# A change to a kernel

A Trainium2 kernel in raw Bass. Each change is traced through the code before it is run; then its result is given, and at the end why.

## The inputs

From the reference program:

~~~python
kernel_name = 'mk_recurrent_d1_jaxref_r8_36ad3b'
~~~

The reference program's inputs, by name, type and shape:

~~~text
L0_attn_X: float32 [2, 1024, 256]
L0_attn_S_n: float32 [2, 256]
L0_attn_W_Q: float32 [256, 256]
L0_attn_hh_b: float32 [256]
L0_attn_gn_weight: float32 [256]
L0_attn_gn_bias: float32 [256]
L0_ffn_Wr: float32 [32, 256]
L0_ffn_br: float32 [32]
L0_ffn_W1: float32 [32, 128, 256]
L0_ffn_W2: float32 [32, 256, 128]
L0_ffn_Ws1: float32 [256, 256]
L0_ffn_Ws2: float32 [256, 256]
~~~

## The kernel

This version passes the check below. Parts that the changes do not touch are left out, as marked.

~~~python
import numpy as np
import concourse.bass as bass
from concourse import mybir
from contextlib import ExitStack
ALU = mybir.AluOpType
ACT = mybir.ActivationFunctionType
AX = mybir.AxisListType
PE_ONLY = [mybir.EngineType.PE]
F32 = mybir.dt.float32
F16 = mybir.dt.float16
I32 = mybir.dt.int32
P = 128
B, T, D = 2, 1024, 256
KC = D // P
E, M = 32, 128
SH = 256
NS = SH // M
N = NS + E
G, EG = 8, E // 8
KG, K = 4, 6
NT = B * T // P
J = 4
NCH = NT // J
CH = J * P
NG, GW = 32, 8
ROPE = 64
WCOLS = 2 * D
WOFF = 2 * WCOLS
DENSE = (4, 2, 0, 0)
BLOCKS = [c for c in range(NCH) if DENSE[c]]
dense_tiles = lambda c: range(c * J, c * J + DENSE[c])
routed_tiles = lambda c: range(c * J + DENSE[c], (c + 1) * J)
ROUTED = [j for c in range(NCH) for j in routed_tiles(c)]
NR = len(ROUTED)
ROUTED_CHUNKS = [c for c in range(NCH) if len(routed_tiles(c))]
seeds_of = lambda b: slice(E * sum(DENSE[c] for c in BLOCKS[:b]), E * sum(DENSE[c] for c in BLOCKS[:b + 1]))
first_routed = lambda c: sum(len(routed_tiles(i)) for i in range(c))
PAIRS = NT // 2
TILES = (K * P * NR + E * (P - 1)) // P
GROUPS = (TILES + J - 1) // J
tiles_of = lambda g: range(g * J, min((g + 1) * J, TILES))
WSTEP = 2
WSTEPS = N // WSTEP
WRING = 6
POOL_STEPS = 8
SCALED = 4
XRING = 8
# ... lines 48 to 55 stand in the diff
W_SCALE = 64.0
WQ_SCALE = 256.0
WR_SCALE = 64.0
SCALE = 2.5
# ... lines 60 to 63 left out
HALF = 4
# ... lines 65 to 77 left out
def build(nc, x, wts, wr, br, wq, hh_b, gn, cos, sin, consts, out, xtab, ytab, gtab):
    with ExitStack() as ctx:
        def sb(name, shape, dt=F32):
            return ctx.enter_context(nc.sbuf_tensor(name, shape, dt))
        def bank(name, shape, dt=F32):
            return ctx.enter_context(nc.psum_tensor(name, shape, dt))
        def sem(name):
            return ctx.enter_context(nc.semaphore(name))
        xs = sb("xs", [P, NT, D])
        xn16 = sb("xn16", [P, NT, 2, D], F16)
        xh = sb("xh", [P, 2, KC, NT * P], F16)
        wt = sb("wt", [P, N, 2, WCOLS], F16)
        acc = xs
# ... lines 91 to 101 stand in the diff
        iota = cst[:, 2 * P:3 * P]
        row_id = cst[:, 3 * P:3 * P + NT]
        id16 = sb("id16", [P, P], F16)
        tri16 = sb("tri16", [P, P], F16)
        incl16 = sb("incl16", [E, E], F16)
        iota6 = sb("iota6", [P, P, K], F16)
        ones16 = sb("ones16", [P, P], F16)
        wr_sb = sb("wr_sb", [P, KC, E])
        wrhi = sb("wrhi", [P, KC, E], F16)
        wrlo = sb("wrlo", [P, KC, E], F16)
# ... lines 112 to 115 left out
        wqhi = sb("wqhi", [P, KC, D], F16)
        wqlo = sb("wqlo", [P, KC, D], F16)
        hbs = sb("hbs", [P, D])
# ... lines 119 to 140 left out
        gnewt = cut(4 * ROPE + 2 * NG, HALF * 2 * NG)
        ghalf = gnewt.bitcast(I32)
        gsum = sb("gsum", [P, J, 2 * G])
        top_g = sb("top_g", [P, J, 8])
# ... lines 145 to 152 stand in the diff
        selm = sb("selm", [P, NR, E], F16)
        cnt = sb("cnt", [E, 1], I32)
        ntf = sb("ntf", [E, P], F16)
        incl = sb("incl", [E, 1])
        step_sb = sb("step_sb", [E, P], F16)
        eoff = sb("eoff", [1, P], I32)
        base_sb = sb("base_sb", [P, E])
        dest = sb("dest", [P, NR, E])
        top_s = sb("top_s", [P, NR, 8])
        slot = sb("slot", [P, NR, K], I32)
        slot_a = sb("slot_a", [P, NR, K], I32)
        slot_b = sb("slot_b", [P, NR, K], I32)
# ... lines 165 to 179 stand in the diff
        hhi = sb("hhi", [P, HRING, CH], F16)
        hlo = sb("hlo", [P, HRING, CH], F16)
        hp = bank("hp", [P, HP, CH])
        rot = bank("rot", [P, 3, 2, D])
        dp = bank("dp", [P, 2, 2, D])
        bp = bank("bp", [P, 2, D])
        flat = lambda b: rot[:, b].rearrange("p a d -> p (a d)")
        turned = lambda b: flat(b).bitcast(F16).rearrange("p (t h r) -> p t h r", t=2, r=P)
        flat_q = bp[:, :, :].rearrange("p a d -> p (a d)")
        flat_g = flat(0)
        prefix = flat(2)
        x_landed = [sem(f"x_landed{c}") for c in range(NCH)]
        consts_landed = sem("consts_landed")
        branch_landed = sem("branch_landed")
        w_landed = [sem(f"w_landed{s}") for s in range(WRING)]
        xtab_stored = sem("xtab_stored")
        gt_stored = sem("gt_stored")
# ... lines 197 to 203 stand in the diff
        split_ready = sem("split_ready")
        var_ready = sem("var_ready")
        root_ready = sem("root_ready")
# ... lines 207 to 226 left out
        eoff_ready = sem("eoff_ready")
# ... lines 228 to 233 left out
        wlo_dve = sem("wlo_dve")
# ... lines 235 to 243 left out
        shared_out = sem("shared_out")
        y_out = sem("y_out")
        y_act = sem("y_act")
        sum_done = sem("sum_done")
        sum_out = sem("sum_out")
        wq_ready = sem("wq_ready")
        wqlo_ready = sem("wqlo_ready")
        q_ready = sem("q_ready")
        hpre_ready = sem("hpre_ready")
        hh_ready = sem("hh_ready")
        hd_ready = sem("hd_ready")
        hsq_ready = sem("hsq_ready")
# ... lines 256 to 262 stand in the diff
        NU = len(UNITS)
        unit_at = {u: k for k, u in enumerate(UNITS)}
        dense_at = [k for k, u in enumerate(UNITS) if u[0] == "dense" and u[2] >= NS]
        dense_no = {k: n for n, k in enumerate(dense_at)}
        gate_loads, gate_at = [], {}
        for n, k in enumerate(dense_at):
            if DENSE[UNITS[k][1]] <= 2 and gate_loads and len(gate_loads[-1]) == 1 and UNITS[gate_loads[-1][0]][1] == UNITS[k][1]:
# ... lines 270 to 273 left out
        def width(k):
            kind, i, u = UNITS[k]
            return P * (len(tiles_of(i)) if kind == "slots" else DENSE[i] if kind == "dense" else J - DENSE[i])
        pairs_of = lambda tiles: [tiles[h:h + 2] for h in range(0, len(tiles), 2)]
        leaves = {}
        for k, (kind, i, u) in enumerate(UNITS):
# ... lines 280 to 288 left out
        y_act_before = lambda v: sum(exit_by_act(*kh) for kh in slot_exits[:v])
        shared_no = {kh: v for v, kh in enumerate(kh for kh in exits if kh not in store_no)}
        sums = [(c, h) for c in BLOCKS for h in range(len(pairs_of(dense_tiles(c))))]
        last_of = {c: unit_at[("dense", c, N - 1)] for c in BLOCKS}
# ... lines 293 to 295 left out
        MEAN_AT = lambda p: Q_AT(p) + 3
        VAR_AT = lambda p: Q_AT(p) + 4
        ROOT_AT = lambda h: VAR_AT(HALF * h + HALF - 1) + 1
# ... lines 299 to 309 stand in the diff
        for j in FINISH:
# ... lines 311 to 322 stand in the diff
        x_tile = lambda a, j: a.rearrange("n p d -> (n p) d").rearrange("(c r jj) d -> c jj r d", c=NCH, jj=J)[j // J, j % J]
        by_act = lambda k: k < EARLY or UNITS[k][0] == "slots"
        act_relus = lambda k: sum(by_act(i) for i in range(k))
        PLACED = EARLY + NR // 2
        def wait_relu(engine, k):
            if by_act(k):
# ... lines 329 to 335 stand in the diff
                engine.wait_ge(lo_dve, dve_lows(k + 1))
            else:
                engine.wait_ge(lo_pool, k + 1 - dve_lows(k + 1))
        def wait_split(engine, s):
            if s < POOL_STEPS:
                engine.wait_ge(wlo_pool, s + 1)
            else:
                engine.wait_ge(wlo_dve, s - POOL_STEPS + 1)
        def wait_y(engine, v):
            if exit_by_act(*slot_exits[v]):
                engine.wait_ge(y_act, y_act_before(v + 1))
            else:
                engine.wait_ge(y_out, v + 1 - y_act_before(v + 1))
# ... lines 349 to 359 left out
        bank_of = {use: n % 3 for n, use in enumerate(uses)}
        def wait_bank(engine, *use):
            n = use_no[use]
            if n < 3:
                engine.wait_ge(shared_out, len(shared_no))
                engine.wait_ge(gt_ready, len(BLOCKS))
            else:
                what, k, h = uses[n - 3]
                if what == "turn":
                    engine.wait_ge(xt_copied, leaves[k][h][-1] + 1)
# ... lines 370 to 372 left out
        def _(sp):
            def load_x(c):
                sp.dma_start(xs[:, c * J:(c + 1) * J, :], x[c * J:(c + 1) * J].rearrange("j p d -> p j d"))\
                  .then_inc(x_landed[c], 16)
            def load_w(s):
                if s >= WRING:
                    wait_split(sp, s - WRING)
                at = s * WSTEP * WCOLS
                sp.dma_start(wst[:, s % WRING, :, :].rearrange("p a w -> p (a w)"), wts[:, at:at + WSTEP * WCOLS])\
                  .then_inc(w_landed[s % WRING], 16)
# ... lines 383 to 391 stand in the diff
                own = gate_loads[n]
                kind, c, u = UNITS[own[0]]
                w = width(own[0])
                sp.dma_start(gate_bc[:, n % GRING, 0:len(own) * w].rearrange("p (u w) -> p u w", w=w),
                             gtab[BLOCKS.index(c), u - NS:u - NS + len(own), 0:w].partition_broadcast(P))\
                  .then_inc(g_landed[n % GRING], 16)
            def store_y(k):
                for h, own in enumerate(leaves[k]):
                    v = store_no[k, h]
                    wait_y(sp, v)
                    sp.dma_start(ytab[own[0] * P:(own[-1] + 1) * P, :].rearrange("(a p) d -> p a d", p=P),
                                 ysb[:, v % YRING, 0:len(own), :]).then_inc(y_stored[v % YRING], 16)
            def load_again(f):
                if f >= J:
                    sp.wait_ge(out_stored[f % J], 16 * (f // J))
                sp.dma_start(xn[:, f % J, :], x_tile(x, FINISH[f])).then_inc(x_again[f % J], 16)
            def store_out(f):
                sp.wait_ge(rows_ready, f + 1)
                sp.dma_start(x_tile(out, FINISH[f]), xn[:, f % J, :]).then_inc(out_stored[f % J], 16)
            W_LOADS = {EARLY: 10, EARLY + 1: 11, EARLY + 2: 12, EARLY + 3: 13, PLACED: 14, PLACED + 1: 15, PLACED + 2: 16}
            load_x(0)
            for dst, src in ((cst[:, :], consts), (wr_sb[:, :, :], wr), (br_sb[:, :], br)):
                sp.dma_start(dst, src).then_inc(consts_landed, 16)
# ... lines 415 to 418 left out
            for dst, src in ((wq_sb[:, :, :], wq), (hbs[:, :], hh_b.partition_broadcast(P)), (gn_sb[:, :], gn),
                             (cos_sb[:, :, :], cos), (sin_sb[:, :, :], sin)):
                sp.dma_start(dst, src).then_inc(branch_landed, 16)
            def store_gates(b):
                sp.wait_ge(gt_ready, b + 1)
                sp.dma_start(gtab[b, :, 0:P * DENSE[BLOCKS[b]]], gt[:, 0:P * DENSE[BLOCKS[b]]]).then_inc(gt_stored, 16)
# ... lines 425 to 429 left out
            store_gates(0)
            sp.wait_ge(gt_stored, 16)
            for n in range(GRING):
# ... lines 433 to 438 stand in the diff
                    load_gate(gate_at[k][0] + GRING)
                if k in W_LOADS:
                    load_w(W_LOADS[k])
                if k == PLACED:
                    store_gates(1)
                    sp.wait_ge(gt_stored, 16 * len(BLOCKS))
                if k == EARLY + 2 * LEAD:
                    for again in range(J):
# ... lines 447 to 453 stand in the diff
                    f += 1
            assert f == NT
            for s in range(J):
                sp.wait_ge(out_stored[s], 16 * (NT // J))
        @block.gpsimd
        def _(pool):
            def row_rstd(c):
                cols = slice(c * J, (c + 1) * J)
# ... lines 462 to 468 left out
            def scale_w(s):
                pool.wait_ge(w_landed[s % WRING], 16 * (s // WRING + 1))
                flat_w = wst[:, s % WRING, :, :].rearrange("p u w -> p (u w)")
                nc.gpsimd.tensor_scalar(flat_w, flat_w, W_SCALE, None, ALU.mult).then_inc(w_scaled, 1)
# ... lines 473 to 496 left out
            def low_h(k):
                pool.wait_ge(hi_done, k + 1)
                nc.gpsimd.tensor_tensor(hlo[:, k % HRING, 0:width(k)], hf[:, k % HP, 0:width(k)],
                                        hhi[:, k % HRING, 0:width(k)], ALU.subtract).then_inc(lo_pool, 1)
# ... lines 501 to 517 left out
            for s in range(2, POOL_STEPS):
                if s < SCALED:
                    scale_w(s)
                low_h(s)
                low_w(s)
            low_h(EARLY)
            for b in range(1, len(BLOCKS)):
                gate_root(b)
            for k in range(EARLY + 1, PLACED):
# ... lines 527 to 555 stand in the diff
                act.wait_ge(rstd_ready, c + 1)
                for j in range(c * J, (c + 1) * J):
                    if j >= J:
                        act.wait_ge(xlo_ready, j - J + 1)
                    nc.scalar.activation(xn[:, j % J, :], xs[:, j, :], ACT.Identity, scale=rstd[:, j:j + 1],
# ... lines 561 to 564 left out
            def high_x(j):
                act.wait_ge(xn_ready, j + 1)
                nc.scalar.activation(xn16[:, j, 0, :], xn[:, j % J, :], ACT.Copy).then_inc(xhi_ready, 1)
            def copy_x(c):
                for i in (2 * c, 2 * c + 1):
                    act.wait_ge(xt_ready, i + 1)
                    own = xh[:, :, :, 2 * i * P:(2 * i + 2) * P].rearrange("p h k (t r) -> p t (h k) r", t=2)
                    nc.scalar.activation(own, turned(i % 2), ACT.Copy).then_inc(xh_ready, 1)
            def tanh_z(c):
# ... lines 574 to 576 left out
                nc.scalar.activation(th[:, c % 2, :, :].rearrange("p j e -> p (j e)"), flat_q[:, 0:J * E], ACT.Tanh,
                                     scale=0.5 / WR_SCALE).then_inc(th_ready, 1)
            def high_w(s):
                act.wait_ge(w_landed[s % WRING], 16 * (s // WRING + 1))
# ... lines 581 to 589 left out
                else:
                    nc.scalar.activation(wt[:, s * WSTEP:(s + 1) * WSTEP, 0, :], wst[:, s % WRING, :, :], ACT.Copy,
                                         scale=W_SCALE).then_inc(whi_ready, 1)
# ... lines 593 to 605 left out
            def square(k):
                gated = k in dense_no
                wait_relu(act, k)
                nc.scalar.activation(hf[:, k % HP, 0:width(k)], hf[:, k % HP, 0:width(k)], ACT.Square,
                                     scale=W_SCALE ** (-0.5 if gated else -1.0))
# ... lines 611 to 614 left out
            def copy_slots(k, h):
                own = leaves[k][h]
                act.wait_ge(t_done, own[-1] + 1)
                if own[0] >= TRING:
                    act.wait_ge(l1_done, unit_at[("slots", (own[0] - TRING) // J, 0)] + 1)
                at = own[0] % TRING
                nc.scalar.activation(xt[:, at:at + len(own), :, :], turned(bank_of["turn", k, h])[:, 0:len(own), :, :], ACT.Copy)\
                  .then_inc(xt_copied, len(own))
            def leave_shared(k):
                for h, own in enumerate(leaves[k]):
                    act.wait_ge(l2_done, exit_no[k, h] + 1)
                    nc.scalar.activation(acc[:, own[0]:own[-1] + 1, :], rot[:, 1, 0:len(own), :], ACT.Copy,
                                         scale=1.0 / W_SCALE).then_inc(shared_out, 1)
            def leave_slots(k, h):
                own, v = leaves[k][h], store_no[k, h]
# ... lines 630 to 636 stand in the diff
                    nc.scalar.activation(acc[:, own[0]:own[-1] + 1, :], dp[:, h, 0:len(own), :], ACT.Copy,
                                         scale=1.0 / W_SCALE).then_inc(sum_out, 1)
# ... lines 639 to 645 stand in the diff
                    act.wait_ge(rows_ready, f - 1)
                nc.scalar.activation(tz[:, f % 2, :], acc[:, j, :], ACT.Tanh, scale=0.5).then_inc(tz_ready, 1)
            act.wait_ge(consts_landed, 16 * 3)
            nc.scalar.activation(id16[:, :], ident, ACT.Copy)
            nc.scalar.activation(brhi[:, :], br_sb[:, :], ACT.Copy, scale=WR_SCALE)
            nc.scalar.activation(wrhi[:, :, :], wr_sb[:, :, :], ACT.Copy, scale=WR_SCALE).then_inc(consts_ready, 1)
            nc.scalar.activation(tri16[:, :], cst[:, P:2 * P], ACT.Copy)
            nc.scalar.activation(incl16[:, :], cst[0:E, 3 * P + NT:3 * P + NT + E], ACT.Copy)
            nc.scalar.activation(iota6[:, :, :], iota.unsqueeze(2).broadcast_to([P, P, K]), ACT.Copy).then_inc(consts_ready, 1)
# ... lines 655 to 675 left out
            for k in range(2, EARLY):
# ... lines 677 to 680 left out
                if k == 6:
                    act.wait_ge(branch_landed, 16 * 5)
                    nc.scalar.activation(wqhi[:, :, :], wq_sb[:, :, :], ACT.Copy, scale=WQ_SCALE).then_inc(wq_ready, 1)
                if k - 2 in leaves:
                    leave_shared(k - 2)
            for k in range(EARLY, END):
# ... lines 687 to 707 left out
                for p in pairs_at(k, BIAS_AT):
                    act.wait_ge(hpre_ready, p + 1)
                    nc.scalar.activation(hh[:, :, :], hpre[:, :, :], ACT.Tanh, scale=1.0 / WQ_SCALE).then_inc(hh_ready, 1)
                for p in pairs_at(k, MEAN_AT):
                    act.wait_ge(hd_ready, p + 1)
                    nc.scalar.activation(hh[:, :, :], hd_of(p), ACT.Square).then_inc(hsq_ready, 1)
                for p in pairs_at(k, SM_AT):
                    act.wait_ge(st_ready, p + 1)
                    for ch in range(KC):
                        op = nc.scalar.activation(sm[:, p // J * 2 * J + ch * J + p % J, :],
                                                  bp[:, ch, :], ACT.Identity,
                                                  scale=gn_sb[:, ch:ch + 1], bias=gn_sb[:, 2 + ch:3 + ch])
# ... lines 720 to 728 left out
        def _(pe):
# ... lines 730 to 754 left out
            def turn_gates(b):
                pe.wait_ge(groot_ready, b + 1)
                if b > 0:
                    pe.wait_ge(eoff_ready, 1)
# ... lines 759 to 762 left out
            def count_before(c):
                n0, n1 = first_routed(c), first_routed(c + 1)
                pe.wait_ge(selm_ready, ROUTED_CHUNKS.index(c) + 1)
# ... lines 766 to 773 left out
            def count():
                pe.wait_ge(th_ready, NCH)
                for i in range(NR):
                    mm = nc.tensor.matmul(flat_q[0:E, 0:1], selm[:, i, :], ones16[:, 0:1], start=(i == 0), stop=(i == NR - 1))
# ... lines 778 to 781 left out
                nc.tensor.matmul(flat_q[0:E, 2 * P:2 * P + 1], incl16[:, :], ntf[:, 0:1], start=True, stop=True,
                                 skip_group_check=True).then_inc(base_ready, 1)
# ... lines 784 to 790 stand in the diff
                    pe.wait_ge(one_ready, i + 1)
                    for k in range(K):
                        mm = nc.tensor.matmul(flat_q[:, 0:P], one_b[:, i % OHRING, :, k], one_a[:, i % OHRING, :, k],
                                              start=(i == 0 and k == 0), stop=(i == NR - 1 and k == K - 1),
# ... lines 795 to 797 left out
            W2 = D
            LO = WCOLS
            at = {}
            def turn_slots(k, h):
                own = leaves[k][h]
                wait_bank(pe, "turn", k, h)
                for q, a in enumerate(own):
                    pe.wait_ge(xg_landed[a % XRING], 16 * (a // XRING + 1))
# ... lines 806 to 812 stand in the diff
                if k >= HP:
                    wait_relu(pe, k - HP)
                if kind == "slots":
                    if i == 0:
                        pe.wait_ge(eoff_ready, 1)
                        pe.wait_ge(wlo_dve, WSTEPS - POOL_STEPS)
                    tiles = tiles_of(i)
                    at[k] = nc.values_load_multi_w_load_instructions(
                        eoff[0:1, tiles[0]:tiles[0] + len(tiles)], engines=PE_ONLY, min_val=NS * WOFF,
                        max_val=(N - 1) * WOFF,
# ... lines 823 to 832 left out
                else:
                    wait_split(pe, u // WSTEP)
# ... lines 835 to 843 left out
            def second_slots(k, h):
                own = leaves[k][h]
                wait_lo(pe, k)
                wait_bank(pe, "leave", k, h)
# ... lines 848 to 857 left out
            def second_shared(k):
                wait_lo(pe, k)
                n = J - DENSE[UNITS[k][1]]
                for h, own in enumerate(leaves[k]):
                    if exit_no[k, h] > 0:
                        pe.wait_ge(shared_out, exit_no[k, h])
# ... lines 864 to 874 left out
            def second_dense(k):
                kind, c, u = UNITS[k]
                wait_lo(pe, k)
                if u == 0 and c != BLOCKS[0]:
                    pe.wait_ge(sum_out, sum(1 for i, h in sums if i < c))
# ... lines 880 to 890 left out
            def queries(p):
                if p == 0:
                    pe.wait_ge(wqlo_ready, 1)
# ... lines 894 to 962 left out
        def _(dve):
            def spread(c):
                dve.wait_ge(x_landed[c], 16)
                rows = range(c * J, (c + 1) * J)
# ... lines 967 to 973 left out
                nc.vector.tensor_scalar(vare[:, cols], mv[:, cols, 1], 1e-5, None, ALU.add).then_inc(var_ready, 1)
# ... lines 975 to 979 left out
            def pick(c):
# ... lines 981 to 1008 left out
                nc.vector.memset(top_e[:, :, K:8], NONE)
# ... lines 1010 to 1013 left out
                if c in ROUTED_CHUNKS:
                    nc.vector.tensor_scalar(selm[:, first_routed(c):first_routed(c + 1), :], emark[:, DENSE[c]:J, 0:E],
# ... lines 1016 to 1033 stand in the diff
                    nc.vector.tensor_scalar(gwork[:, cols].bitcast(I32), bits, 1, None, ALU.logical_shift_right)
                    dve.drain()
                    nc.vector.tensor_scalar(gseed[:, cols].bitcast(I32), gwork[:, cols].bitcast(I32), -1.0, float(MAGIC),
                                            ALU.mult, ALU.add).then_inc(gate_ready, 1)
            def low_w(s):
                dve.wait_ge(whi_ready, s + 1)
                nc.vector.scalar_tensor_tensor(wt[:, s * WSTEP:(s + 1) * WSTEP, 1, :], wst[:, s % WRING, :, :], W_SCALE,
                                               wt[:, s * WSTEP:(s + 1) * WSTEP, 0, :], ALU.mult, ALU.subtract)\
                  .then_inc(wlo_dve, 1)
# ... lines 1043 to 1060 left out
            def add_bias(p):
                if p == 0:
                    dve.wait_ge(wlo_pool, POOL_STEPS)
# ... lines 1064 to 1066 left out
                nc.vector.scalar_tensor_tensor(hpre[:, :, ROPE:D], bp[:, :, ROPE:D], 0.0, bias(ROPE, D),
                                               ALU.max, ALU.add).then_inc(hpre_ready, 1)
            def group_mean(p):
# ... lines 1070 to 1072 left out
                if p == 0:
                    dve.wait_ge(xtab_stored, 16 * len(ROUTED_CHUNKS))
                nc.vector.scalar_tensor_tensor(grouped(hd_of(p)), per_group(gmean), -1.0 / GW, grouped(hh),
                                               ALU.mult, ALU.add).then_inc(hd_ready, 1)
# ... lines 1077 to 1079 left out
            def group_root(step):
                dve.drain()
                if step == 0:
                    nc.vector.tensor_scalar(gvar, gvar, 1.0 / GW, 1e-5, ALU.mult, ALU.add)
                    dve.drain()
                    nc.vector.tensor_scalar(ghalf, gvar.bitcast(I32), 1, None, ALU.logical_shift_right)
                    dve.drain()
                    nc.vector.tensor_scalar(grstd.bitcast(I32), ghalf, -1.0, float(MAGIC), ALU.mult, ALU.add)
                else:
                    nc.vector.scalar_tensor_tensor(gnewt, grstd, -0.5, gvar, ALU.mult, ALU.mult)
                    dve.drain()
                    nc.vector.tensor_tensor(gnewt, gnewt, grstd, ALU.mult)
                    dve.drain()
                    nc.vector.scalar_tensor_tensor(grstd, gnewt, 1.5, grstd, ALU.add, ALU.mult)
            def group_norm(p):
# ... lines 1095 to 1110 stand in the diff
                w = width(k)
                o, z = hf[:, k % HP, 0:w], hp[:, k % HP, 0:w]
                if k in dense_no:
                    n, part = gate_at[k]
                    dve.wait_ge(g_landed[n % GRING], 16 * (n // GRING + 1))
                    op = nc.vector.scalar_tensor_tensor(o, z, 0.0, gate_bc[:, n % GRING, part * w:(part + 1) * w],
                                                        ALU.max, ALU.mult)
# ... lines 1118 to 1120 left out
            def low(k):
                dve.wait_ge(hi_done, k + 1)
                nc.vector.scalar_tensor_tensor(hlo[:, k % HRING, 0:width(k)], hf[:, k % HP, 0:width(k)], 1.0,
                                               hhi[:, k % HRING, 0:width(k)], ALU.mult, ALU.subtract).then_inc(lo_dve, 1)
            def leave_slots(k, h):
                own, v = leaves[k][h], store_no[k, h]
                dve.wait_ge(l2_done, exit_no[k, h] + 1)
                if v >= YRING:
# ... lines 1129 to 1143 stand in the diff
                nc.vector.scalar_tensor_tensor(acc[:, j, :], tz[:, f % 2, :], 1.0, acc[:, j, :], ALU.add, ALU.mult)
                dve.drain()
                if f == 0:
                    dve.wait_ge(sm_ready, PAIRS)
                nc.vector.scalar_tensor_tensor(acc[:, j, :], acc[:, j, :], 0.5, sm[:, j, :], ALU.mult, ALU.mult)
                dve.drain()
                dve.wait_ge(x_again[f % J], 16 * (f // J + 1))
                nc.vector.tensor_tensor(xn[:, f % J, :], acc[:, j, :], xn[:, f % J, :], ALU.add).then_inc(rows_ready, 1)
            def one_hot(i):
                if i >= OHRING:
                    dve.wait_ge(one_used, i - OHRING + 1)
# ... lines 1155 to 1165 left out
            nc.vector.scalar_tensor_tensor(brlo[:, :], br_sb[:, :], WR_SCALE, brhi[:, :], ALU.mult, ALU.subtract)
            nc.vector.scalar_tensor_tensor(wrlo[:, :, :], wr_sb[:, :, :], WR_SCALE, wrhi[:, :, :],
                                           ALU.mult, ALU.subtract).then_inc(split_ready, 1)
            spread(1)
            spread(2)
            shifts(1)
            spread(3)
            shifts(2)
# ... lines 1174 to 1188 stand in the diff
            dve.drain()
            nc.vector.tensor_scalar(step_sb[:, :], iota[0:E, :], incl[:, 0:1], None, ALU.is_ge).then_inc(step_ready, 1)
            dve.wait_ge(prefix_ready, len(ROUTED_CHUNKS))
            nc.vector.scalar_tensor_tensor(dest[:, :, :], base_sb[:, :].unsqueeze(1).broadcast_to([P, NR, E]), float(P),
                                           prefix[:, 0:NR * E].rearrange("p (j e) -> p j e", e=E), ALU.mult, ALU.add)
            dve.drain()
            nc.vector.scalar_tensor_tensor(dest[:, :, :], dest[:, :, :], 1.0, selm[:, :, :], ALU.add, ALU.mult)
            dve.drain()
            for i in range(NR):
                nc.vector.max(top_s[:, i, :], dest[:, i, :])
            dve.drain()
            nc.vector.tensor_scalar(slot[:, :, :], top_s[:, :, 0:K], -1.0, None, ALU.add)
            dve.drain()
            nc.vector.tensor_scalar(slot_a[:, :, :], slot[:, :, :], 7, None, ALU.logical_shift_right)
            nc.vector.tensor_scalar(slot_b[:, :, :], slot[:, :, :], P - 1, None, ALU.bitwise_and)
            dve.drain()
# ... lines 1205 to 1218 stand in the diff
                    relu(EARLY + i // 2)
            dve.wait_ge(one_used, NR)
# ... lines 1221 to 1244 stand in the diff
                    add_bias(p)
                for p in pairs_at(k, MEAN_AT):
                    group_mean(p)
                for h in range(PAIRS // HALF):
                    if 0 <= k - ROOT_AT(h) <= NEWTON:
                        group_root(k - ROOT_AT(h))
                for p in pairs_at(k, VAR_AT):
# ... lines 1252 to 1261 stand in the diff
    import concourse.bacc as bacc
    from concourse.bass_utils import run_bass_kernel_spmd
    arr = lambda a: np.asarray(a)
    flat = np.ascontiguousarray
    w1 = np.concatenate([arr(L0_ffn_Ws1).reshape(NS, M, D), arr(L0_ffn_W1)])
    w2 = np.concatenate([arr(L0_ffn_Ws2).reshape(D, NS, M).transpose(1, 0, 2), arr(L0_ffn_W2)])
    w1 = w1.reshape(N, M, KC, P).transpose(3, 0, 2, 1).reshape(P, N, D)
# ... lines 1269 to 1273 left out
    rows = np.arange(P)
# ... lines 1275 to 1280 left out
    arrays = {
        "x": flat(arr(L0_attn_X).reshape(NT, P, D)),
        "wts": flat(np.concatenate([w1, w2], axis=2).reshape(P, N * WCOLS)),
        "wr": flat(arr(L0_ffn_Wr).T.reshape(KC, P, E).transpose(1, 0, 2)),
        "br": arr(L0_ffn_br).reshape(1, E),
        "wq": flat(arr(L0_attn_W_Q).reshape(KC, P, D).transpose(1, 0, 2)),
# ... lines 1287 to 1289 left out
        "sin": by_tile(np.sin(angle.astype(np.float64)) * sign),
        "consts": consts,
    }
# ... lines 1293 to 1299 stand in the diff
    r = run_bass_kernel_spmd(nc, [{f"in_{k}": a for k, a in arrays.items()}], core_ids=[0])
    return flat(r.results[0]["out"].reshape(B, T, D))
~~~

## The check

Each version is built for the chip and then run in the instruction-level simulator with its race detector on. The run must end, and the outputs must be finite and agree with the reference within bounds. A version can fail by a data race, a semaphore race, a deadlock, NaN or inf, wrong values, a read of memory that it has not written, or a refusal by the build. The simulator fills memory that was never written with NaN and refuses most reads of bytes that still belong to an earlier tile.

## Change 1, to the kernel above

~~~diff
--- before.py
+++ after.py
@@ -48,8 +48,9 @@
 TRING = 8
 HP = 2
 HRING = 4
-YRING = 3
-KRING = 12
+YRING = 6
+ROW = D + E
+TURNS = 2
 OHRING = 4
 GRING = 3
 LEAD = 12
@@ -91,11 +92,10 @@
         sm = xn16[:, :, :, :].rearrange("p j h d -> p j (h d)").bitcast(F32)
         wst = sb("wst", [P, WRING, WSTEP, WCOLS])
         stage = wst[:, :, :, :].rearrange("p s u w -> p (s u w)")
-        yk = stage[:, 0:KRING * D].rearrange("p (n d) -> p n d", d=D)
-        late = stage[:, KRING * D:WRING * WSTEP * WCOLS].rearrange("p (n t d) -> p n t d", t=2, d=D)
-        ysb = late[:, 0:YRING]
-        hpre, hh = late[:, YRING], late[:, YRING + 1]
-        gvar, grstd = late[:, YRING + 2, 0], late[:, YRING + 2, 1]
+        late = stage.rearrange("p (n t d) -> p n t d", t=2, d=D)
+        ysb = late[:, WRING - YRING // 2:WRING + YRING // 2]
+        hpre, hh = late[:, 2 * WRING - 3], late[:, 2 * WRING - 2]
+        gvar, grstd = late[:, 2 * WRING - 1, 0], late[:, 2 * WRING - 1, 1]
         hd_of = lambda p: sm[:, p // J * 2 * J + p % J:p // J * 2 * J + p % J + J + 1:J, :]
         cst = sb("cst", [P, 3 * P + NT + E])
         ident = cst[:, 0:P]
@@ -145,8 +145,8 @@
         gmark = sb("gmark", [P, J, 2 * G])
         gmask = sb("gmask", [P, J, G])
         top_e = sb("top_e", [P, J, 8])
-        wsum = sb("wsum", [P, J])
-        wrec = sb("wrec", [P, J])
+        wsum = sb("wsum", [P, NT])
+        wrec = sb("wrec", [P, NT])
         gate = sb("gate", [P, NT, E])
         tz = sb("tz", [P, 2, D])
         gt = tz[0:E, :, :].rearrange("e j d -> e (j d)")
@@ -165,15 +165,20 @@
         fa = sb("fa", [P, NR, K], F16)
         fb = sb("fb", [P, NR, K], F16)
         ids = sb("ids", [P, P], I32)
-        eq = sb("eq", [P, 2, K, E])
-        root = eq[:, 0, 0:J, :]
-        wk = sb("wk", [P, NR, K])
-        xgt = sb("xgt", [P, (XRING + TRING) * 2 * D], F16)
-        xg = xgt[:, 0:XRING * 2 * D].rearrange("p (a h d) -> p a h d", h=2, d=D)
-        xt = xgt[:, XRING * 2 * D:(XRING + TRING) * 2 * D].rearrange("p (a h r) -> p a h r", h=2 * KC, r=P)
+        root = sb("root", [P, J, E])
+        eid = sb("eid", [P, P])
+        was_iota = iota6[:, :, :].rearrange("p r k -> p (r k)").bitcast(F32)
+        own_e = was_iota[:, 0:4 * E].rearrange("p (h n e) -> p h n e", h=2, n=2)
+        sgate = was_iota[:, 4 * E:4 * E + TILES]
+        TURNED = XRING * 2 * ROW
+        xgt = sb("xgt", [P, TURNED + TRING * 2 * D], F16)
+        xg32 = xgt[:, 0:TURNED].bitcast(F32).rearrange("p (a w) -> p a w", w=ROW)
+        xg = xgt[:, 0:TURNED].rearrange("p (a w) -> p a w", w=2 * ROW)
+        xt = xgt[:, TURNED:TURNED + TRING * 2 * D].rearrange("p (a h r) -> p a h r", h=2 * KC, r=P)
         hots = xgt[:, 0:2 * OHRING * P * K].rearrange("p (w s r k) -> p w s r k", w=2, k=K, r=P)
-        wq_sb = xgt[:, 2 * OHRING * P * K:2 * OHRING * P * K + 2 * KC * D].bitcast(F32).rearrange("p (k d) -> p k d", d=D)
-        spare = xgt[:, 2 * OHRING * P * K:2 * OHRING * P * K + 2 * P].bitcast(F32)
+        WQ = TURNED + TRING * 2 * D - 2 * KC * D
+        wq_sb = xgt[:, WQ:WQ + 2 * KC * D].bitcast(F32).rearrange("p (k d) -> p k d", d=D)
+        spare = xgt[:, WQ - 2 * P:WQ].bitcast(F32)
         one_a = hots[:, 0]
         one_b = hots[:, 1]
         hf = sb("hf", [P, HP, CH])
@@ -197,7 +202,10 @@
         g_landed = [sem(f"g_landed{s}") for s in range(GRING)]
         xg_landed = [sem(f"xg_landed{s}") for s in range(XRING)]
         y_stored = [sem(f"y_stored{s}") for s in range(YRING)]
-        yk_landed = [sem(f"yk_landed{s}") for s in range(KRING)]
+        added = [sem(f"added{i}") for i in range(NR)]
+        gates_stored = sem("gates_stored")
+        weighed = sem("weighed")
+        sgate_ready = sem("sgate_ready")
         x_again = [sem(f"x_again{s}") for s in range(J)]
         out_stored = [sem(f"out_stored{s}") for s in range(J)]
         consts_ready = sem("consts_ready")
@@ -256,7 +264,6 @@
         hnorm_ready = sem("hnorm_ready")
         st_ready = sem("st_ready")
         sm_ready = sem("sm_ready")
-        yk_used = sem("yk_used")
         tz_ready = sem("tz_ready")
         rows_ready = sem("rows_ready")
         UNITS, EARLY = units()
@@ -299,11 +306,13 @@
         NORM_AT = lambda p: ROOT_AT(p // HALF) + NEWTON + 1 + p % HALF
         TURN_AT = lambda p: BIAS_AT(PAIRS - 1) + 1 + 2 * p
         SM_AT = lambda p: TURN_AT(p) + 1
-        WK_AT = lambda i: NORM_AT(HALF - 1) + 1 + i
         assert SM_AT(PAIRS - 1) < NU and ROOT_AT(0) + NEWTON <= VAR_AT(HALF)
         assert all(TURN_AT(p) > NORM_AT(p) for p in range(PAIRS))
-        ADD_AT = unit_at[("slots", GROUPS - 1, 0)] + 5
-        adds_by = lambda k: max(0, min(NR * K, (k - ADD_AT + 1) * NR * K // (NU - ADD_AT)))
+        ADD_AT = unit_at[("slots", GROUPS - 1, 0)] + 4
+        TURN = NR // TURNS
+        results = [(i, n) for t in range(TURNS) for n in range(K) for i in range(t * TURN, (t + 1) * TURN)]
+        added_by = lambda i: results.index((i, K - 1)) + 3
+        gathered_by = lambda k: sum(DENSE[UNITS[n][1]] // 2 for n in range(ADD_AT, min(k, NU)))
         last_sm = SM_AT(PAIRS - 1)
         FINISH = [j for j in dense_tiles(BLOCKS[0])] + ROUTED + [j for c in BLOCKS[1:] for j in dense_tiles(c)]
         finish_at, after = {}, 0
@@ -311,12 +320,12 @@
             if j in dense_tiles(BLOCKS[0]):
                 ready = max(last_of[BLOCKS[0]] + 6, last_sm + 2)
             elif j in ROUTED:
-                ready = max(k for k in range(NU) if adds_by(k - 1) < K * (ROUTED.index(j) + 1)) + 2
+                ready = min([k for k in range(NU) if gathered_by(k) > added_by(ROUTED.index(j))] + [NU])
             else:
                 ready = NU + 3
             after = finish_at[j] = max(ready, after + 1)
         finishing = lambda k: [j for j in FINISH if finish_at[j] == k]
-        END = after + 1
+        END = after + 2
         block = ctx.enter_context(nc.Block())
         pairs_at = lambda k, at: [p for p in range(PAIRS) if at(p) == k]
         by_quad = lambda a: a[:, :, :, :].rearrange("p h k (c r jj) -> p h k c r jj", c=NCH, jj=J)
@@ -329,7 +338,7 @@
                 engine.wait_ge(relu_act, act_relus(k + 1))
             else:
                 engine.wait_ge(relu_dve, k + 1 - act_relus(k + 1))
-        low_by_dve = lambda k: PLACED <= k < ADD_AT or (k >= ADD_AT and k % 4 != 0)
+        low_by_dve = lambda k: k >= PLACED
         dve_lows = lambda k: sum(low_by_dve(i) for i in range(k))
         def wait_lo(engine, k):
             if low_by_dve(k):
@@ -383,9 +392,14 @@
             def store_xtab(c):
                 sp.wait_ge(xlo_ready, (c + 1) * J)
                 at = (c - ROUTED_CHUNKS[0]) * CH
-                sp.dma_start(xtab[at:at + CH, :].rearrange("(j p) d -> p j d", p=P),
-                             xn16[:, c * J:(c + 1) * J, :, :].rearrange("p j h d -> p j (h d)"))\
+                sp.dma_start(xtab[at:at + CH, 0:D].rearrange("(j p) d -> p j d", p=P), sm[:, c * J:(c + 1) * J, :])\
                   .then_inc(xtab_stored, 16)
+            def store_token_gates(c):
+                sp.wait_ge(weighed, 1)
+                at = (c - ROUTED_CHUNKS[0]) * CH + DENSE[c] * P
+                n = J - DENSE[c]
+                sp.dma_start(xtab[at:at + n * P, D:ROW].rearrange("(j p) e -> p j e", p=P),
+                             gate[:, c * J + DENSE[c]:(c + 1) * J, :]).then_inc(gates_stored, 16)
             def load_gate(n):
                 if n >= GRING:
                     wait_relu(sp, gate_loads[n - GRING][-1])
@@ -433,6 +447,8 @@
                 load_gate(n)
             load_w(8)
             load_w(9)
+            for c in ROUTED_CHUNKS:
+                store_token_gates(c)
             f = 0
             for k in range(EARLY, END + 1):
                 if k in gate_at and k == gate_loads[gate_at[k][0]][-1] and gate_at[k][0] + GRING < len(gate_loads):
@@ -447,7 +463,7 @@
                         load_again(again)
                 if k - 2 in leaves and UNITS[k - 2][0] == "slots":
                     store_y(k - 2)
-                for j in finishing(k - 1):
+                for j in finishing(k - 2):
                     store_out(f)
                     if f + J < NT:
                         load_again(f + J)
@@ -527,29 +543,23 @@
                 low_h(k)
             pool.wait_ge(ids_ready, 1)
             pool.wait_ge(xtab_stored, 16 * len(ROUTED_CHUNKS))
+            pool.wait_ge(gates_stored, 16 * len(ROUTED_CHUNKS))
             for a in range(TILES):
                 if a >= XRING:
                     pool.wait_ge(t_done, a - XRING + 1)
-                nc.gpsimd.indirect_dma_start(xg[:, a % XRING, :, :].rearrange("p h d -> p (h d)"), None, xtab,
+                    pool.wait_ge(sgate_ready, a - XRING + 1)
+                nc.gpsimd.indirect_dma_start(xg32[:, a % XRING, :], None, xtab,
                                              bass.IndirectOffsetOnAxis(ids[:, a:a + 1], 0))\
                   .then_inc(xg_landed[a % XRING], 16)
             for s in range(YRING):
                 pool.wait_ge(y_stored[s], 16 * len(range(s, len(slot_exits), YRING)))
-            pool.wait_ge(wlo_dve, WSTEPS - POOL_STEPS)
-            def gather_result(n):
-                if n >= KRING:
-                    pool.wait_ge(yk_used, n - KRING + 1)
-                nc.gpsimd.indirect_dma_start(yk[:, n % KRING, :], None, ytab,
-                                             bass.IndirectOffsetOnAxis(slot[:, n // K, n % K:n % K + 1], 0))\
-                  .then_inc(yk_landed[n % KRING], 16)
-            n = 0
-            for k in range(ADD_AT, NU):
-                while n < min(NR * K, adds_by(k - 1) + KRING):
-                    gather_result(n)
-                    n += 1
-                if not low_by_dve(k):
-                    low_h(k)
-            assert n == NR * K
+            pool.wait_ge(shared_out, len(shared_no))
+            for i, n in results:
+                if n > 0:
+                    pool.wait_ge(added[i], 16 * n)
+                nc.gpsimd.indirect_dma_start(acc[:, ROUTED[i], :], None, ytab,
+                                             bass.IndirectOffsetOnAxis(slot[:, i, n:n + 1], 0),
+                                             compute_op=ALU.add).then_inc(added[i], 16)
         @block.scalar
         def _(act):
             def normalise(c):
@@ -630,7 +640,11 @@
                 act.wait_ge(l2_done, exit_no[k, h] + 1)
                 if v >= YRING:
                     act.wait_ge(y_stored[v % YRING], 16 * (v // YRING))
-                nc.scalar.activation(ysb[:, v % YRING, 0:len(own), :], rot[:, bank_of["leave", k, h], 0:len(own), :], ACT.Copy).then_inc(y_act, 1)
+                act.wait_ge(sgate_ready, own[-1] + 1)
+                for q, a in enumerate(own):
+                    op = nc.scalar.activation(ysb[:, v % YRING, q, :], rot[:, bank_of["leave", k, h], q, :], ACT.Copy,
+                                              scale=sgate[:, a:a + 1])
+                op.then_inc(y_act, 1)
             def leave_sum(c):
                 for h, own in enumerate(pairs_of(dense_tiles(c))):
                     act.wait_ge(sum_done, BLOCKS.index(c) + 1)
@@ -639,7 +653,7 @@
             def tanh_sum(j):
                 f = FINISH.index(j)
                 if j in ROUTED:
-                    act.wait_ge(yk_used, K * (ROUTED.index(j) + 1))
+                    act.wait_ge(added[ROUTED.index(j)], 16 * K)
                 else:
                     act.wait_ge(sum_out, 1 + max(n for n, (c, h) in enumerate(sums) if c == j // J))
                 if f >= 2:
@@ -784,7 +798,7 @@
             def experts():
                 pe.wait_ge(gt_ready, 1)
                 pe.wait_ge(step_ready, 1)
-                nc.tensor.matmul(flat_g[0:1, 0:P], ones16[0:E, 0:1], step_sb[:, :], start=True, stop=True,
+                nc.tensor.matmul(flat_g[:, 0:P], ones16[0:E, :], step_sb[:, :], start=True, stop=True,
                                  skip_group_check=True).then_inc(eid_ready, 1)
             def place(tiles):
                 for i in tiles:
@@ -806,7 +820,7 @@
                     for half in range(2):
                         for kc in range(KC):
                             mm = nc.tensor.transpose(turned(bank_of["turn", k, h])[:, q, half * KC + kc, :],
-                                                     xg[:, a % XRING, half, kc * P:(kc + 1) * P], id16[:, :])
+                                                     xg[:, a % XRING, half * D + kc * P:half * D + (kc + 1) * P], id16[:, :])
                     mm.then_inc(t_done, 1)
             def first(k):
                 kind, i, u = UNITS[k]
@@ -1016,18 +1030,21 @@
                                             MARK, None, ALU.is_ge).then_inc(selm_ready, 1)
                 nc.vector.scalar_tensor_tensor(gate[:, c * J:(c + 1) * J, :], emark[:, :, 0:E], MARK, ss[:, :, :],
                                                ALU.is_ge, ALU.mult).then_inc(picked, 1)
-            def weigh(c):
-                own = gate[:, c * J:(c + 1) * J, :]
-                dve.drain()
-                nc.vector.tensor_reduce(wsum[:, :], own, AX.X, ALU.add)
-                dve.drain()
-                nc.vector.tensor_scalar(wsum[:, :], wsum[:, :], 1e-20, None, ALU.add)
-                dve.drain()
-                nc.vector.reciprocal(wrec[:, :], wsum[:, :])
-                dve.drain()
-                nc.vector.scalar_tensor_tensor(own, own, SCALE / W_SCALE,
-                                               wrec[:, :].unsqueeze(2).broadcast_to([P, J, E]), ALU.mult, ALU.mult)
-                if c in BLOCKS:
+            def weigh(c0, c1):
+                rows = slice(c0 * J, c1 * J)
+                own, tot, rec = gate[:, rows, :], wsum[:, rows], wrec[:, rows]
+                dve.drain()
+                nc.vector.tensor_reduce(tot, own, AX.X, ALU.add)
+                dve.drain()
+                nc.vector.tensor_scalar(tot, tot, 1e-20, None, ALU.add)
+                dve.drain()
+                nc.vector.reciprocal(rec, tot)
+                dve.drain()
+                op = nc.vector.scalar_tensor_tensor(own, own, SCALE / W_SCALE,
+                                                    rec.unsqueeze(2).broadcast_to([P, (c1 - c0) * J, E]), ALU.mult, ALU.mult)
+                if c0 > 0:
+                    op.then_inc(weighed, 1)
+                for c in [b for b in BLOCKS if c0 <= b < c1]:
                     cols = seeds_of(BLOCKS.index(c))
                     bits = gate[:, c * J:c * J + DENSE[c], :].rearrange("p j e -> p (j e)").bitcast(I32)
                     dve.drain()
@@ -1095,16 +1112,18 @@
                 dve.drain()
                 nc.vector.tensor_tensor(grouped(hd_of(p)), grouped(hd_of(p)), per_group(grstd[:, of_pair(p)]), ALU.mult)\
                   .then_inc(hnorm_ready, 1)
-            def slot_gates(i):
-                n = min(2, NR - i)
-                j = ROUTED[i]
-                e = eq[:, 0:n, :, :]
-                nc.vector.tensor_tensor(e, dest[:, i:i + n, :].unsqueeze(2).broadcast_to([P, n, K, E]),
-                                        top_s[:, i:i + n, 0:K].unsqueeze(3).broadcast_to([P, n, K, E]), ALU.is_equal)
-                dve.drain()
-                nc.vector.tensor_tensor(e, e, gate[:, j:j + n, :].unsqueeze(2).broadcast_to([P, n, K, E]), ALU.mult)
-                dve.drain()
-                nc.vector.tensor_reduce(wk[:, i:i + n, :], e, AX.X, ALU.add)
+            def slot_gates(k, h):
+                own = leaves[k][h]
+                n = len(own)
+                at, e = own[0] % XRING, own_e[:, h, 0:n, :]
+                nc.vector.tensor_tensor(e, iota[:, 0:E].unsqueeze(1).broadcast_to([P, n, E]),
+                                        eid[:, own[0]:own[0] + n].unsqueeze(2).broadcast_to([P, n, E]), ALU.is_equal)
+                dve.drain()
+                for a in own:
+                    dve.wait_ge(xg_landed[a % XRING], 16 * (a // XRING + 1))
+                nc.vector.tensor_tensor(e, e, xg32[:, at:at + n, D:ROW], ALU.mult)
+                dve.drain()
+                nc.vector.tensor_reduce(sgate[:, own[0]:own[0] + n], e, AX.X, ALU.add).then_inc(sgate_ready, n)
             def relu(k):
                 dve.wait_ge(l1_done, k + 1)
                 wait_lo(dve, k - HP)
@@ -1129,15 +1148,9 @@
                     dve.wait_ge(y_stored[v % YRING], 16 * (v // YRING))
                 elif v == 0:
                     dve.wait_ge(wlo_pool, POOL_STEPS)
-                nc.vector.tensor_copy(ysb[:, v % YRING, 0:len(own), :], rot[:, bank_of["leave", k, h], 0:len(own), :]).then_inc(y_out, 1)
-            def add(n):
-                j = ROUTED[n // K]
-                dve.wait_ge(yk_landed[n % KRING], 16 * (n // KRING + 1))
-                if n == 0:
-                    dve.wait_ge(shared_out, len(shared_no))
-                nc.vector.scalar_tensor_tensor(acc[:, j, :], yk[:, n % KRING, :], wk[:, n // K, n % K:n % K + 1],
-                                               acc[:, j, :], ALU.mult, ALU.add).then_inc(yk_used, 1)
-                dve.drain()
+                nc.vector.tensor_tensor(ysb[:, v % YRING, 0:len(own), :], rot[:, bank_of["leave", k, h], 0:len(own), :],
+                                        sgate[:, own[0]:own[0] + len(own)].unsqueeze(2).broadcast_to([P, len(own), D]),
+                                        ALU.mult).then_inc(y_out, 1)
             def finish(j):
                 f = FINISH.index(j)
                 dve.wait_ge(tz_ready, f + 1)
@@ -1174,15 +1187,15 @@
             shifts(3)
             for c in range(NCH):
                 pick(c)
-            weigh(BLOCKS[0])
+                if c == 0:
+                    weigh(0, 1)
             dve.wait_ge(count_ready, 1)
             nc.vector.tensor_scalar(cnt[:, :], flat_q[0:E, 0:1], float(P - 1), None, ALU.add)
             dve.drain()
             nc.vector.tensor_scalar(cnt[:, :], cnt[:, :], 7, None, ALU.logical_shift_right)
             dve.drain()
             nc.vector.tensor_copy(ntf[:, :], cnt[:, :].broadcast_to([E, P])).then_inc(nt_ready, 1)
-            for c in BLOCKS[1:]:
-                weigh(c)
+            weigh(1, NCH)
             dve.wait_ge(base_ready, 1)
             nc.vector.tensor_copy(incl[:, :], flat_q[0:E, 2 * P:2 * P + 1])
             nc.vector.tensor_copy(base_sb[:, :], flat_q[:, P:P + E])
@@ -1205,14 +1218,10 @@
             nc.vector.tensor_copy(fa[:, :, :], slot_a[:, :, :])
             nc.vector.tensor_copy(fb[:, :, :], slot_b[:, :, :])
             dve.wait_ge(eid_ready, 1)
-            nc.vector.tensor_scalar(eoff[:, :], flat_g[0:1, 0:P], float(E - 1), float(WOFF), ALU.min, ALU.mult)
+            nc.vector.tensor_scalar(eid[:, :], flat_g[:, 0:P], float(E - 1), None, ALU.min)
             dve.drain()
-            nc.vector.tensor_scalar(eoff[:, :], eoff[:, :], float(NS * WOFF), None, ALU.add).then_inc(eoff_ready, 1)
+            nc.vector.tensor_scalar(eoff[:, :], eid[0:1, :], float(WOFF), float(NS * WOFF), ALU.mult, ALU.add).then_inc(eoff_ready, 1)
             dve.wait_ge(consts_ready, 2)
-            dve.wait_ge(wq_ready, 1)
-            nc.vector.tensor_scalar(hbs[:, :], hbs[:, :], WQ_SCALE, None, ALU.mult)
-            nc.vector.scalar_tensor_tensor(wqlo[:, :, :], wq_sb[:, :, :], WQ_SCALE, wqhi[:, :, :],
-                                           ALU.mult, ALU.subtract).then_inc(wqlo_ready, 1)
             for i in range(NR):
                 one_hot(i)
                 if i % 2 == 1:
@@ -1221,24 +1230,26 @@
             nc.vector.tensor_scalar(spare[:, :], flat_q[:, 0:P], 0.0, row_id[:, ROUTED[-1]:ROUTED[-1] + 1], ALU.is_equal, ALU.mult)
             dve.drain()
             nc.vector.scalar_tensor_tensor(ids[:, :], flat_q[:, 0:P], -1.0, spare[:, :], ALU.add, ALU.add).then_inc(ids_ready, 1)
+            dve.wait_ge(wq_ready, 1)
+            nc.vector.tensor_scalar(hbs[:, :], hbs[:, :], WQ_SCALE, None, ALU.mult)
+            nc.vector.scalar_tensor_tensor(wqlo[:, :, :], wq_sb[:, :, :], WQ_SCALE, wqhi[:, :, :],
+                                           ALU.mult, ALU.subtract).then_inc(wqlo_ready, 1)
             for k in range(PLACED, END):
                 if k < NU and not by_act(k):
                     relu(k)
                 if k - 2 in leaves and UNITS[k - 2][0] == "slots":
                     leave_slots(k - 2, 0)
+                if k + 1 < NU and UNITS[k + 1][0] == "slots" and len(leaves[k + 1]) > 1:
+                    slot_gates(k + 1, 1)
                 if k - 1 < NU and low_by_dve(k - 1):
                     low(k - 1)
                 if k - 2 in leaves and UNITS[k - 2][0] == "slots" and len(leaves[k - 2]) > 1 and not exit_by_act(k - 2, 1):
                     leave_slots(k - 2, 1)
+                if k + 2 < NU and UNITS[k + 2][0] == "slots":
+                    slot_gates(k + 2, 0)
                 for s in range(POOL_STEPS, WSTEPS):
                     if k == PLACED + ((s - POOL_STEPS) // 2 if s < WRING + POOL_STEPS else s - POOL_STEPS - 3):
                         low_w(s)
-                for c in ROUTED_CHUNKS:
-                    if c not in BLOCKS and k == PLACED + 5 + c:
-                        weigh(c)
-                for i in range(0, NR, 2):
-                    if k == WK_AT(i):
-                        slot_gates(i)
                 for p in pairs_at(k, ROT_AT):
                     rotate(p)
                 for p in pairs_at(k, BIAS_AT):
@@ -1252,10 +1263,7 @@
                     group_var(p)
                 for p in pairs_at(k, NORM_AT):
                     group_norm(p)
-                if k < NU:
-                    for n in range(adds_by(k - 1), adds_by(k)):
-                        add(n)
-                for j in finishing(k):
+                for j in finishing(k - 1):
                     finish(j)
 def kernel(L0_attn_X, L0_attn_S_n, L0_attn_W_Q, L0_attn_hh_b, L0_attn_gn_weight, L0_attn_gn_bias,
            L0_ffn_Wr, L0_ffn_br, L0_ffn_W1, L0_ffn_W2, L0_ffn_Ws1, L0_ffn_Ws2):
@@ -1293,7 +1301,7 @@
     nc = bacc.Bacc("TRN2", target_bir_lowering=False, num_devices=1)
     args = [nc.dram_tensor(f"in_{k}", a.shape, F32, kind="ExternalInput").ap() for k, a in arrays.items()]
     out = nc.dram_tensor("out", (NT, P, D), F32, kind="ExternalOutput").ap()
-    xtab = nc.dram_tensor("xtab", (len(ROUTED_CHUNKS) * CH, 2 * D), F16, kind="Internal").ap()
+    xtab = nc.dram_tensor("xtab", (len(ROUTED_CHUNKS) * CH, ROW), F32, kind="Internal").ap()
     ytab = nc.dram_tensor("ytab", (TILES * P, D), F32, kind="Internal").ap()
     gtab = nc.dram_tensor("gtab", (len(BLOCKS), E, CH), F32, kind="Internal").ap()
     build(nc, *args, out, xtab, ytab, gtab)
~~~

### Trace

1. Hunks in order.
- Constants: `YRING` 3 to 6, `KRING` gone, `ROW = 288`, `TURNS = 2`.
- `late` covers all of `wst`; `ysb`, `hpre`, `hh`, `gvar`, `grstd` are re-indexed.
- `wsum` and `wrec` become [P, NT].
- `eq` and `wk` go. `root` and `eid` are tensors. `own_e` and `sgate` are laid over `iota6`. `xgt` is relaid.
- Semaphores `added`, `gates_stored`, `weighed`, `sgate_ready` replace `yk_landed`, `yk_used`.
- Schedule: `ADD_AT`, `results`, `gathered_by`, `finish_at`, `END`.
- `low_by_dve` is `k >= PLACED`.
- SP stores `xtab` as F32 and adds gate columns; `store_out` moves to `finishing(k - 2)`.
- Pool gathers rows of 288 and accumulates results into `acc`.
- ACT and DVE scale by `sgate` on leaving PSUM; `experts` fills 128 partitions; `weigh` takes a range; `wqlo` moves later.

2. Staging overlay. `stage` holds 6·2·512 = 6144 floats, so `late` has 12 entries of 512, two per `wst` slot. `ysb` is entries 3 to 8: second half of slot 1, slots 2 and 3, first half of slot 4. `hpre` is 9, `hh` 10, `gvar`/`grstd` 11; the old base was 3072 floats (entry 6), so the old 6+3, 6+4, 6+5 are the same bytes. Can a weight step still be in slots 1 to 4? The last tenants are s = 13, 14, 15, 16, all lowered by DVE. The PE waits `pe.wait_ge(wlo_dve, WSTEPS - POOL_STEPS)` = 9 before the first slots unit, and every `ysb` writer waits `l2_done` of such a unit. Step 13 was loaded only after `wait_split(sp, 7)`, which needs `wlo_pool` 8. Closed for both ACT and DVE.

3. Ring of 6. v = 0..5 have no wait, v = 6 waits `16 * (6 // 6)` on `y_stored[0]`, and so on. Pool's final waits count `range(s, len(slot_exits), YRING)`, which matches the stores per slot.

4. `xgt` layout in F16 elements: `TURNED` = 8·2·288 = 4608, total 8704. `hots` is 0..6144, `spare` 7424..7680, `wq_sb` 7680..8704. No overlap while these live together. `xt` is 4608 + 512a, so its slots 6 and 7 are exactly `wq_sb`, and `wqlo` is now computed after `ids_ready`. Can ACT copy tiles 6 and 7 before DVE has read `wq_sb`? `copy_slots` itself names no DVE event. However DVE issues `wqlo` before its `for k in range(PLACED, END)` loop, and the loop's relus and the low weights up to s = 16 at `PLACED + 5` are later on that in-order queue. ACT's `square` for gated units from `PLACED` waits `relu_dve`, whose increments come after `wqlo` on DVE. The exact ACT order is left out; on the printed lines the read precedes. `xg` over `hots` is freed by `dve.wait_ge(one_used, NR)` before `ids_ready`, and `spare` is read before it as well.

5. `iota6` overlay: 768 F16 are 384 floats; `own_e` takes 128, and `sgate` takes TILES = 11744 // 128 = 91, ending at 219. The readers of `iota6` are the one-hots on DVE, finished behind `one_used` ≥ NR; `slot_gates` runs only in the later loop. Closed.

6. Table contents. `sm` is `xn16` seen as F32, 256 floats per tile, hence the same bits as hi and lo. A gathered row puts hi at F16 0..256, lo at 256..512, gates at float 256..288; the transpose index `half * D + kc * P` and `xg32[:, at:at + n, D:ROW]` agree. Gate columns of chunk 1 tiles 4 and 5 are never written. Are they read? `ids` names routed tokens, and empty slots take `row_id[:, ROUTED[-1]]`, tile 15, which is stored. Pool waits 16·3 on both `xtab_stored` and `gates_stored`, totals of all increments, so no partial count passes.

7. `weighed` comes once, from `weigh(1, NCH)`, after every pick. `gate_ready` still rises for block 0, then block 1. `weigh(0, 1)` now runs before pick(1); `wsum`, `wrec` columns are disjoint. Whether `gwork` shares bytes with pick's scratch is left out.

8. `experts`: lhsT [32,128], rhs [32,128], output [128,128] in bank rot 0, within 512 columns. `eid` is the expert per tile on all partitions, and `eoff` = eid·1024 + 2048 as before. `turn_gates(1)` still waits `eoff_ready`, which follows the `flat_g` read. PSUM, DVE and PE uses are legal.

9. `slot_gates` ordering. Unit u gets half 0 at k = u−2 and half 1 at u−1, so `sgate_ready` rises in tile order, also for adjacent units (half 1 of u precedes half 0 of u+1 in an iteration). The last group is 88, 89 and 90. `at` is 0, 2, 4 or 6, so a pair never wraps. Pool refills a ring place only after both `t_done` and `sgate_ready` of the old tile, so neither the bytes nor `xg_landed` advance under a waiting engine.

10. Does DVE read `sgate` fresh in `leave_slots`? The reduce is followed by `low(u)` on DVE at k = u+1; the PE's `wait_lo` consumes that, then `l2_done` comes back to DVE. The Trainium skill's VectorE page warns that a same-engine read-after-write is not safe by itself; this round trip supplies a semaphore. ACT waits `sgate_ready` for `own[-1] + 1`. Closed.

11. Deadlock between DVE and Pool: the gather of tile 8 needs `t_done` 1 and `sgate_ready` 1, both from group 0. DVE blocks for group 2 no earlier than two iterations after group 0's own, by which point the relus that group 0's PE work needs are issued. The first gather needs `gates_stored`; SP reaches it after `load_w(9)`, which needs `wlo_pool` 4 only. No cycle appears in the printed lines.

12. Result adds. Each tile's six accumulates are chained by `pool.wait_ge(added[i], 16 * n)`; the DMA page says an accumulate's destination is unprotected and must wait on the earlier semaphore, and this does. The base comes from `leave_shared`, covered by `shared_out`; the source by all `y_stored`. Accumulation is issued from GpSimd, as required. ACT reads after `16 * K` = 96. The gates are already in `ysb`, so the scale SCALE / W_SCALE appears once.

13. Tail. ACT tanh at iteration f, DVE finish one later, SP store two later; `END = after + 2` gives DVE k = after+1, and SP's `END + 1` gives after+2, so `f == NT` holds. Pool's adds need only stores at u+2 and shared units, so ACT's wait for 96 cannot block them. With `low_by_dve` true from `PLACED`, Pool's lows end at `PLACED − 1`, matching `wait_lo`.

14. Space: −1536 −240 +96 +512 +512 +1024 = +368 bytes per partition, small. Semaphores rise by about 3. `ACT.Copy` with a per-partition `scale` is the one new operand form; the ScalarE page allows a [128,1] pointer scale.

15. Forecast: no fault is forced by the printed lines. The riskiest access is the accumulate into `acc`, closed by `pool.wait_ge(added[i], 16 * n)`; next is `wq_sb` under `xt` slots 6 and 7, closed by the relu chain. A pass is expected.

Verdict before the run: it passes the check (chance of passing: 80 in 100).

### Result

The version produced NaN or inf.

~~~text
NonfiniteError: xtab has 1056 nan elements, 2.864583333333333% of the runs that the gather moves
~~~

## Trying a fix

The message's 1056 is 33 rows of E = 32 gates, and its 2.864583 percent makes the gather 36864 elements, 128 rows of ROW = 288. Step 6 checked which tiles are stored, not their row order. `xtab` keeps `load_x`'s order: row 128j + p of a chunk. Routing tiles follow `by_quad` and `x_tile`, "(c r jj)": partition r of tile jj is row 4r + jj, and `row_id`, left out, likely names that row. Change 1's `store_token_gates` writes gates as "(j p) e -> p j e" from `DENSE[c] * P`. Chunk 1's rows 0 to 255 stay unwritten, yet routed tokens there (jj 2 or 3, r < 64) are gathered. Gates elsewhere meet wrong tokens. The gate store must use the quad order; `store_xtab`, whose source is natural, stays.

~~~diff
--- before.py
+++ after.py
@@ -397,7 +397,6 @@
             def store_token_gates(c):
                 sp.wait_ge(weighed, 1)
-                at = (c - ROUTED_CHUNKS[0]) * CH + DENSE[c] * P
-                n = J - DENSE[c]
-                sp.dma_start(xtab[at:at + n * P, D:ROW].rearrange("(j p) e -> p j e", p=P),
+                at = (c - ROUTED_CHUNKS[0]) * CH
+                sp.dma_start(xtab[at:at + CH, D:ROW].rearrange("(r jj) e -> r jj e", jj=J)[:, DENSE[c]:J, :],
                              gate[:, c * J + DENSE[c]:(c + 1) * J, :]).then_inc(gates_stored, 16)
             def load_gate(n):
~~~

Each gate row now lands at 4r + jj of its chunk, beside the same token's hi and lo halves. Only chunk 1's rows with jj 0 and 1 keep unwritten gates, and those tokens are dense, so no slot names them; empty slots take tile 15. The three stores and the count of 48 stay. The risk is a later fault hidden by this one, in the left-out scratch layout or the new result adds. Chance of passing: 82 in 100.

The patched version passed the check.

The run confirms that the gate rows belong in quad order. The patched version was not run on a chip. The patch cures the fault, since each gate row now lands beside its own token's halves, and it gives up nothing of the change: the three stores and the waits on 48 stay. The line that builds `row_id` is left out, but the kernel before the change passes, with `store_xtab` in natural order and `store_out` writing by `x_tile`, so `ids` has to name row 4r + jj of the chunk. No other printed store mixes the two orders.

## Why change 1 failed

The deciding rule, that both halves of a table row belong to one token, comes from the code: `load_x` and `store_xtab` follow one order, and `x_tile` and `by_quad` the other.

The kernel before the change stored only features in `xtab`. It kept `gate`, `dest` and `slot` on the same partitions. A chip would be harmed: leftover DRAM bytes would serve as gates, and chunks 2 and 3 would give finite but wrong ones.

The trace in hindsight. Step 6 failed where it answered its own question "Are they read?" with "`ids` names routed tokens, and empty slots take `row_id[:, ROUTED[-1]]`, tile 15, which is stored." That sentence holds by itself, but as an answer it assumed that a routing tile and a 128-row block of `xtab` are the same tokens. It compared column offsets inside a row and did not map `gate[p, j]` to a token.

For chunk 1, r = 0, jj = 2 the token is row 2 of the chunk, while the store starts at row 256. That one example shows the hole before the run, so step 15's "no fault is forced by the printed lines" was false as well.

Step 6 also took the gates of chunks 2 and 3 as right; they were fully written but at permuted rows. The patched version passes with the change's other lines as they were, so the check met no second fault.

To carry over. When a change adds columns from another tensor to a table gathered by row, write down which token stands at partition p of tile j in each source and check that both stores put it in the same row. One sample can mislead: partition 0 of a chunk's first tile is the same token in both orders here. Do so above all where the kernel shows two rearrangements such as `(c r jj)` and `(j p)`.
